# A change to a kernel

A Trainium2 kernel in raw Bass. Each change is traced through the code before it is run; then its result is given, and at the end why.

## The inputs

From the reference program:

~~~python
kernel_name = 'mk_gnn_preln_d4_gnn_r16_d17c29'
~~~

The reference program's inputs, by name, type and shape:

~~~text
x: float32 [6250, 256]
src: int32 [106250]
dst: int32 [106250]
edge_type_8: int32 [106250]
L0_gnn_Wq: float32 [256, 256]
L0_gnn_bq: float32 [256]
L0_gnn_Wk: float32 [256, 256]
L0_gnn_bk: float32 [256]
L0_gnn_Wv: float32 [256, 256]
L0_gnn_bv: float32 [256]
L1_gnn_W_in: float32 [256, 256]
L1_gnn_b_in: float32 [256]
L1_gnn_W_out: float32 [256, 256]
L1_gnn_b_out: float32 [256]
L1_gnn_W_ih: float32 [768, 512]
L1_gnn_b_ih: float32 [768]
L1_gnn_W_hh: float32 [768, 256]
L1_gnn_b_hh: float32 [768]
L2_gnn_weight: float32 [8, 256, 256]
L2_gnn_sl_w: float32 [256, 256]
L2_gnn_sl_b: float32 [256]
L3_gnn_W: float32 [256, 256]
L3_gnn_att_src: float32 [8, 32]
L3_gnn_att_dst: float32 [8, 32]
L3_gnn_bias: float32 [256]
L3_gnn_gamma: float32 [256]
L3_gnn_beta: float32 [256]
~~~

## The kernel

This version passes the check below. Parts that the changes do not touch are left out, as marked.

~~~python
from contextlib import ExitStack
import numpy as np
import concourse.bass as bass
from concourse import mybir
F32, I32, U8, BF16 = mybir.dt.float32, mybir.dt.int32, mybir.dt.uint8, mybir.dt.bfloat16
ALU, ACT, AX = mybir.AluOpType, mybir.ActivationFunctionType, mybir.AxisListType
DVE = mybir.EngineType.DVE
PE = mybir.EngineType.PE
P = 128
N, D, HEADS, DH, RELS, EDGES = 6250, 256, 8, 32, 8, 106250
TILES = 50
NP = TILES * P
COLS = 16 * -(-EDGES // (16 * P))
# ... lines 14 to 19 stand in the diff
SUMW = ACCW + HEADS
ROW = 2 * D + HEADS
BIG = 2.0 ** 126
HW = DH + 1
# ... lines 24 to 30 stand in the diff
    def bind(self, eng):
        self.eng = eng
        return self
    def enter(self, k, per):
        self.start = self.base + self.n
        self.per = per
        self.base, self.n = self.start + k * per, 0
    def leave(self, iters):
        assert self.n == self.per, f"{self.n} steps in an iteration, {self.per} were stated"
# ... lines 40 to 52 left out
def build(nc, ctx, a, out):
    def sb(name, shape, dt=F32):
        return ctx.enter_context(nc.sbuf_tensor(name, shape, dt))
    def sem(name):
        return ctx.enter_context(nc.semaphore(name))
    def dram(name, shape, dt=F32):
        return nc.dram_tensor(name, shape, dt).ap()
# ... lines 60 to 65 left out
    def tile_rows(table, t, width=None):
        return table[bass.ds(t * P, P), :] if width is None else table[bass.ds(t * P, P), 0:width]
# ... lines 68 to 70 left out
    h1_tab = dram("h1_tab", [NP, D])
    hw_tab = dram("hw_tab", [NP * RELS, D])
    xh_tab = dram("xh_tab", [NP, ACCW])
    x1_tab, x2_tab, xs_tab, x3_tab = (dram(n, [NP, D]) for n in ("x1_tab", "x2_tab", "xs_tab", "x3_tab"))
    acc = sb("acc", [P, TILES * SUMW])
    kh = sb("kh", [P, TILES * KHW])
    acc3 = acc[:, :].rearrange("p (t f) -> p t f", f=SUMW)
    kh3 = kh[:, :].rearrange("p (t f) -> p t f", f=KHW)
    rows = sb("rows", [P, RING, ROW])
    oh = sb("oh", [P, 2, GROUP, P])
    oht = sb("oht", [P, 2, GROUP, P])
# ... lines 82 to 89 left out
    src_i = sb("src_i", [P, SLOTS], I32)
    rel_i = sb("rel_i", [P, SLOTS], I32)
    dl = sb("dl", [P, SLOTS])
    last = sb("last", [P, SLOTS])
    shared = sb("shared", [P, SLOTS // GROUP * P], U8)
    links = shared[0:1, 0:2 * SLOTS]
    gb_out = shared[0:3, 2 * SLOTS:2 * SLOTS + 6 * D].bitcast(BF16)
    adst_at_i = shared[64:65, 4 * SLOTS:8 * SLOTS].bitcast(I32)
    tile_i = shared[64:65, 0:4 * SLOTS].bitcast(I32)
    out_at_i, acc_at_i, key_at_i = (shared[64:65, 4 * k * SLOTS:4 * (k + 1) * SLOTS].bitcast(I32) for k in (1, 2, 3))
    wts = sb("wts", [P, 22 * D])
    ident, iota_row = sb("ident", [P, P]), sb("iota_row", [P, P])
# ... lines 102 to 107 stand in the diff
    def landed(use):
        return 16 * (use + 2)
    waits = {e: sem(f"waits_{e}") for e in ("dve",)}
    def waited(eng, name):
        eng.sem_inc(waits[name], 1)
    def now(i, p, n=2):
        return n * i + p + n + 1
    def prev(i, p, n=2):
        return n * i + p + 1
    progs = {k: [] for k in ("sync", "gpsimd", "vector", "scalar", "tensor")}
    def stage_of(**parts):
        for k in progs:
            progs[k].append(parts.get(k))
    weights_sem = sem("weights")
    weights = [0]
    KEYS, EROWS = 1024, P * COLS // 1024
# ... lines 124 to 139 left out
    tcount = wts[:, 0:PROWS * PBLK]
    tile1_pad = wts[0:PROWS, 256:256 + PBLK]
    tile1_pad_i = small[0:PROWS, 16:16 + PBLK].bitcast(I32)
    n_i, rest_i, pad_i = (wts[0:PROWS, 288 + 16 * k:288 + 16 * k + PBLK].bitcast(I32) for k in range(3))
    pad_f = wts[0:PROWS, 336:336 + PBLK]
    part_f = wts[:, 352:353]
    part_i = wts[:, 353:354].bitcast(I32)
    PHASES = LAST_K - FIRST_K
    bit_i = wts[:, 360:360 + PHASES + 1].bitcast(I32)
    turn_i = wts[:, 376:376 + PHASES].bitcast(I32)
# ... lines 150 to 160 left out
    place0 = rows[0:3, :, :].rearrange("p r w -> p (r w)")
# ... lines 162 to 166 left out
    def const_sync(sp):
        for to, name in ((u_dst, "dst"), (u_src, "src"), (u_typ, "typ")):
            sp.dma_start(to, a[name].rearrange("p c -> (p c)").rearrange("(r k) -> r k", k=KEYS)).then_inc(loaded, 16)
# ... lines 170 to 173 left out
    def const_gpsimd(pool):
        g = nc.gpsimd
        for b in range(RING):
            pool.dma_start(oh[:, 0, b, 0:8] if b < GROUP else oh[:, 1, b - GROUP, 0:8],
                           a["x"][0:P, 0:8]).then_inc(ring[b], 16)
# ... lines 179 to 185 left out
        g.memset(ident[:, :], 0.0).then_inc(consts, 1)
        pool.wait_ge(consts, CONSTS - 1)
        g.affine_select(out=ident[:, :], in_=ident[:, :], compare_op=ALU.not_equal, fill=1.0,
                        base=0, pattern=[[-1, P]], channel_multiplier=1).then_inc(consts, 1)
        for b in range(RING):
            pool.wait_ge(ring[b], landed(-1))
# ... lines 192 to 210 left out
    def merge(c, to, of, d, flip=False, hi=None):
        v = nc.vector
        lo, hi = blocks(of, d)[:, :, 0], blocks(of, d)[:, :, 1] if hi is None else hi
        to_lo, to_hi = blocks(to, d)[:, :, 0], blocks(to, d)[:, :, 1]
# ... lines 215 to 220 left out
    def const_vector(dve):
# ... lines 222 to 262 left out
        at = 0
# ... lines 264 to 285 left out
        assert at == SORTED
# ... lines 287 to 292 left out
    def const_tensor(pe):
# ... lines 294 to 306 left out
        at = sum(range(1, FIRST_K + 1)) % 2
        for m in range(PHASES):
            for half, stages in enumerate((1, m + 1)):
                at = (at + stages) % 2
                pe.wait_ge(cols_ready, 2 * m + half + 1)
                for b in range(PBLK):
                    mm = t.transpose(ps_cols(half)[:, b * P:(b + 1) * P], keys[at][:, b * P:(b + 1) * P], ident[:, :])
# ... lines 314 to 333 left out
    ends_row = wts[0:1, 4500:4500 + SLOTS]
    last_node = wts[0:1, 2900:2900 + P]
    last_slot = wts[0:1, 3100:3100 + SLOTS]
    links2 = links.rearrange("p (s j) -> p s j", j=2)
    def reload_sync(sp):
        sp.wait_ge(flags_set, 1)
        for to, of in ((breaks_on, on16), (breaks_back, back16)):
            sp.dma_start(to.rearrange("(g s) e -> g s e", s=GROUP), of).then_inc(flags_out, 16)
# ... lines 342 to 345 left out
    def reload_vector(dve):
# ... lines 347 to 361 left out
        c.step(v.tensor_scalar(rel_i[:, :], slot_i, (1 << NODE_BIT) - 1, None, ALU.bitwise_and))
# ... lines 363 to 367 left out
        c.step(v.tensor_scalar(acc_at_i, tile_i, 4.0 * SUMW, float(ACC_AT), ALU.mult, ALU.add))
        c.step(v.tensor_scalar(key_at_i, tile_i, 4.0 * KHW, float(KH_AT), ALU.mult, ALU.add))
# ... lines 370 to 386 left out
    def reload_tensor(pe):
        def turn_blocks(bank, of):
            for s in range(GROUP):
                mm = nc.tensor.transpose(psum[:, bank + s // 4, (s % 4) * P:(s % 4 + 1) * P], of(s), ident[:, :])
# ... lines 391 to 395 left out
        for b in range(2):
            half = slice(b * SLOTS // 2, (b + 1) * SLOTS // 2)
            mm = nc.tensor.matmul(psum[0:1, b, 0:SLOTS // 2], ident[:, P - 1:P], ends_f[:, half], start=True, stop=True)
# ... lines 399 to 406 left out
    flat = rows[:, :, :].rearrange("p r w -> p (r w)")
    place = [0]
    def carve(*shape, part=P, of=flat):
        size = int(np.prod(shape))
        at = place[0]
        place[0] += 2 * size
        assert place[0] <= of.shape[1]
# ... lines 414 to 437 left out
    def stream(sp, lo, table, outputs, used):
        def load(i, p):
            sp.wait_ge(used, prev(i, p))
            sp.dma_start(xb[p], tile_rows(table, 2 * (i - lo) + p)).then_inc(x_in[p], 16)
        def step(i, p, more):
            if more:
                load(i + 1, p)
            outputs(i, p)
        load(lo, 0)
        load(lo, 1)
# ... lines 448 to 465 left out
    def turn(pe, i, p):
        pe.wait_ge(norm_ready, now(i, p))
        for k in range(2):
            mm = nc.tensor.transpose(psum[:, p, k * P:(k + 1) * P], nb[p][:, k * P:(k + 1) * P], ident[:, :])
# ... lines 470 to 473 left out
    def project(to, p, w, width, at, size, bias=None):
        for k in range(2):
            mm = nc.tensor.matmul(to, ht[p][:, k * P:(k + 1) * P], w[:, k * width + at:k * width + at + size],
                                  start=k == 0, stop=bias is None and k == 1)
        if bias is not None:
            mm = nc.tensor.matmul(to, ones16, bias, start=False, stop=True)
        return mm
    def load_weights(sp, *pairs):
        for to, of in pairs:
            sp.dma_start(to, of).then_inc(weights_sem, 16)
# ... lines 484 to 488 left out
    def l0_sync(sp):
        load_weights(sp, (wts[:, 0:2 * W0].rearrange("p (k n) -> p k n", k=2), kmajor(a["w0"], 2)))
        def outputs(i, p):
            sp.wait_ge(a_ready, now(i, p))
            sp.dma_start(tile_rows(qv_tab, 2 * i + p), qv[p]).then_inc(out_a[p], 16)
        def store_hots(first, to):
            for g in range(first, to):
                sp.wait_ge(hot_made, g + 1)
                sp.dma_start(hots[g * P:(g + 1) * P, :], hot_buf[g % HOTS]).then_inc(hots_out[g % HOTS], 16)
        def load(i, p):
            sp.wait_ge(b_ready, prev(i, p))
            sp.dma_start(xb[p], tile_rows(a["x"], 2 * i + p)).then_inc(x_in[p], 16)
        stored = 0
        load(0, 0)
        load(0, 1)
        for i in range(TI):
            for p in range(2):
                if i + 1 < TI:
                    load(i + 1, p)
# ... lines 508 to 559 left out
    def l0_tensor(pe):
        def step(i, p, ni, np_):
            pe.wait_ge(ht_ready, now(i, p))
            pe.wait_ge(a_ready, prev(i, p))
            project(psum[:, 2 + p, :], p, wts, W0, 0, 2 * D, brow[:, 0:2 * D]).then_inc(qv_ps, 1)
            if ni is not None:
                turn(pe, ni, np_)
            pe.wait_ge(dve_evac, prev(i, p))
            project(psum[:, 4 + p, 0:D], p, wts, W0, 2 * D, D, brow[:, 2 * D:3 * D]).then_inc(proj_ps, 1)
        pe.wait_ge(weights_sem, 16)
        turn(pe, 0, 0)
        tile_loop(pe, 0, step)
    HOTS = 6
    hot_made, hots_out = sem("hot_made"), [sem(f"hots_out{b}") for b in range(HOTS)]
    oht_flat = oht[:, :, :, :].rearrange("p h g e -> p (h g e)")
    hot_at = [oh[:, b // 2, 4 * (b % 2):4 * (b % 2) + 4].rearrange("p g e -> p (g e)") for b in range(4)]
# ... lines 576 to 586 stand in the diff
            skip_runtime_bounds_check_because="a minimum with TILES - 1 made them")
        return tiles
    def slot_places(engine, s0, count, of, start, each):
        _, places = nc.values_load_multi_w_load_instructions(
            of[0:1, bass.ds(s0, count)], engines=[engine], min_val=start, max_val=start + 4 * (TILES - 1) * each,
            skip_runtime_bounds_check_because="a minimum with TILES - 1 made the tiles that they are made of")
        return [p.with_bounds(min_val=start, max_val=start + 4 * (TILES - 1) * each, guaranteed_mod_val=start % 4,
                              out_of_modulus=4) - start for p in places]
    def acc_places(s0, count):
        return slot_places(DVE, s0, count, acc_at_i, ACC_AT, SUMW)
    def at_place(table, place, width):
        return table[:, :].bitcast(U8)[:, bass.ds(place, 4 * width)].bitcast(F32)
    def one_hots(dve, j, s0, h, to=oh, local=dl):
        if to is oh:
            dve.wait_ge(agg_done, prev(j, h * GROUP + GROUP - 1, RING))
        nc.vector.tensor_tensor(
# ... lines 603 to 612 stand in the diff
        to = at_place(sums, place, width)
        nc.vector.tensor_tensor(to, to, psum[:, banks[b % len(banks)], 0:width], ALU.add).then_inc(acc_done, 1)
    oht_ps, oht_sb, wide_ready = sem("oht_ps"), sem("oht_sb"), sem("wide_ready")
    inherit_ready = sem("inherit_ready")
    key_ps, pair_used = sem("key_ps"), sem("pair_used")
    score_ready, score_ps = sem("score_ready"), sem("score_ps")
    alpha_ready = sem("alpha_ready")
# ... lines 620 to 624 left out
    def keep_warm(bank, count):
        busy = ident[:, :].bitcast(BF16).unsqueeze(1).to_broadcast([P, 2, 2 * P])
        for _ in range(count):
            nc.tensor.matmul(bank, ones[:, :].bitcast(BF16)[:, 0:P], busy, start=True, stop=True)
    def dot_attention():
        banks = (1, 5, 6, 7)
        groups = [(j, h) for j in range(ITERS) for h in range(2)]
        vat = D
        dot_at = [0]
        def place_of(size, part=P, count=2):
            at = dot_at[0]
            dot_at[0] += count * size
            assert dot_at[0] <= 4000
            return [wts[0:part, at + k * size:at + (k + 1) * size] for k in range(count)]
# ... lines 639 to 662 left out
        def slot(j, h):
            return j * RING + h * GROUP
        def nth(j, h):
            return 2 * j + h + 1
        def group_rows(h):
            return rows[:, h * GROUP:(h + 1) * GROUP, :]
        def value_heads(h):
            return group_rows(h)[:, :, vat:vat + ACCW].rearrange("p s (h d) -> p s h d", d=HW)
        def on_gpsimd(pool):
            for j in range(ITERS):
                for b in range(RING):
                    s = j * RING + b
                    gather(pool, j, b, qv_tab, ROW, src_i[:, s:s + 1])
# ... lines 676 to 694 left out
        def places_of(j, h):
            return slot_places(PE, slot(j, h), GROUP, key_at_i, KH_AT, KHW)
# ... lines 697 to 703 left out
        def turn_scores(pe, j, h):
# ... lines 705 to 707 left out
            nc.tensor.matmul(ps_score, padded[h][:, GH:], ident[:, :], start=False, stop=True).then_inc(score_ps, 1)
# ... lines 709 to 719 left out
        def differences(pe, j, h):
            pe.wait_ge(across_ready, nth(j, h))
            nc.tensor.matmul(ps_diff, ident[:, :], score[h], start=True, stop=False)
            nc.tensor.matmul(ps_diff, across[h][0:GH], negated[0:GH], start=False, stop=True).then_inc(diff_ps, 1)
        def fall_of_node(pe, j, h):
            pe.wait_ge(wide_ready, nth(j, h))
            pe.wait_ge(oht_sb, min(now(j, h + 1), now(ITERS - 1, 1)))
            node = oh[0:1, h, 0]
            nc.tensor.matmul(ps_fall, node, by_link(bound[h])[:, :, 0], start=True, stop=False)
            nc.tensor.matmul(ps_fall, node, inherited[h], start=False, stop=True).then_inc(fall_ps, 1)
        def sums_of(pe, j, h, slots):
            pe.wait_ge(wide_ready, nth(j, h))
# ... lines 732 to 738 stand in the diff
            places = places_of(0, 0)
            for q in range(4):
                keys_of(pe, 0, 0, q, places)
            turn_hot(pe, 0, 1)
            turn_scores(pe, 0, 0)
            places = places_of(0, 1)
            keys_of(pe, 0, 1, 0, places)
# ... lines 746 to 777 left out
        def keep_turned(act, j, h):
            act.wait_ge(oht_ps, now(j, h))
            act.wait_ge(key_ps, prev(j, 4 * h + 3, 8))
            nc.scalar.copy(oht[:, h].rearrange("p g e -> p (g e)"), ps_turn).then_inc(oht_sb, 1)
        def widen(act, j, h):
            act.wait_ge(group_in[h], 48 * (j + 1))
            act.wait_ge(agg_done, prev(j, h * GROUP + GROUP - 1, RING))
            nc.scalar.copy(oh[:, h].rearrange("p g e -> p (g e)"),
# ... lines 786 to 827 left out
        def multiply_keys(dve, j, h, q):
            for b in range(2):
                dve.wait_ge(ring[h * GROUP + 2 * q + b], landed(j))
# ... lines 831 to 860 left out
        def lower_sums(dve, c, j, h, place):
            dve.wait_ge(alpha_ready, now(j, h))
            dve.wait_ge(acc_done, now(j, h * GROUP - 1, RING))
            acc0 = at_place(acc, place, ACCW).rearrange("p (h d) -> p h d", d=HW)
# ... lines 865 to 872 left out
        def add(dve, j, h, s, places):
            accumulate(dve, j, h * GROUP + s, places[s], ACCW, banks)
        def begin(dve, c):
# ... lines 876 to 883 left out
            c.step(v.tensor_copy(flipped, ident[:, ::-1]))
            c.step(v.tensor_copy(paired[:, 0::2], ident[:, GH:]))
            c.step(v.tensor_copy(paired[:, 1::2], ident[:, 0:GH]))
            c.step(v.tensor_scalar(negated, ident[:, 0:GH], -1.0, None, ALU.mult))
            c.then(v.tensor_copy(ident16, ident[:, :]))
            dve.sem_inc(begun, 1)
        def on_vector(dve):
# ... lines 891 to 926 left out
                if more:
                    scan_across(dve, c, *more)
                add(dve, j, h, 7, places)
                if later:
                    multiply_keys(dve, *later, 0)
                if more:
                    places = acc_places(slot(*more), GROUP)
# ... lines 934 to 942 stand in the diff
        edge_at = [0]
        def place_of(size, part=P, count=2):
            at = edge_at[0]
            edge_at[0] += count * size
            assert edge_at[0] <= wts.shape[1]
            return [wts[0:part, at + k * size:at + (k + 1) * size] for k in range(count)]
        LINK = 2 * GROUP
# ... lines 950 to 976 left out
        def summed(n):
            return RING + slots_before + n + 1
        def grouped(g):
            return 48 * (len(groups) // 2 + g // 2 + 1)
        def held(n):
            return flat[:, n % HELD * SUMW:(n % HELD + 1) * SUMW]
        def group_rows(g):
            at = g % THIRDS * GROUP * SUMW
            return flat[:, at:at + GROUP * SUMW].rearrange("p (s w) -> p s w", w=SUMW)
# ... lines 986 to 993 stand in the diff
            for n in range(SLOTS):
                if n >= HELD:
                    pool.wait_ge(agg_done, summed(n - HELD))
                nc.gpsimd.indirect_dma_start(held(n)[:, 0:ACCW], None, xh_tab,
                                             bass.IndirectOffsetOnAxis(src_i[:, n:n + 1], 0)).then_inc(row_in(n)[0], 16)
        def on_sync(sp):
            for g in groups:
# ... lines 1001 to 1019 left out
        def edge_scores(pe, g, places):
# ... lines 1021 to 1023 left out
            nc.tensor.matmul(ps_edge, ident[:, :], value_heads(g)[:, :, :, DH], start=True, stop=False)
            pe.wait_ge(oht_sb, done(g))
            for s in range(GROUP):
                node = adst.bitcast(U8)[:, bass.ds(places[s], 4 * ADSTW)].bitcast(BF16)[:, 1::2]
# ... lines 1028 to 1031 left out
        def turn_scores(pe, g):
# ... lines 1033 to 1035 left out
            nc.tensor.matmul(ps_score, padded[g % 2][:, GH:], ident[:, :], start=False, stop=True).then_inc(score_ps, 1)
# ... lines 1037 to 1044 left out
        def fall_of_node(pe, g):
            pe.wait_ge(wide_ready, nth(g))
            pe.wait_ge(oht_sb, done(min(g + 1, groups[-1])))
            node = oh[0:1, g % 2, 0]
            nc.tensor.matmul(ps_fall, node, by_link(bound[g % 2])[:, :, 0], start=True, stop=False)
            nc.tensor.matmul(ps_fall, node, inherited[g % 2], start=False, stop=True).then_inc(fall_ps, 1)
        def differences(pe, g):
            pe.wait_ge(across_ready, nth(g))
            nc.tensor.matmul(ps_diff, ident[:, :], score[g % 2], start=True, stop=False)
            nc.tensor.matmul(ps_diff, across[g % 2][0:GH], negated[0:GH], start=False, stop=True).then_inc(diff_ps, 1)
        def top_of_edges(pe, g):
            pe.wait_ge(alpha_ready, done(g))
            nc.tensor.matmul(ps_top, across[g % 2][0:GH], ident[0:GH, 0:GH], start=True, stop=True).then_inc(top_ps, 1)
        def sums_of(pe, g, slots):
            pe.wait_ge(wide_ready, nth(g))
            for s in slots:
# ... lines 1061 to 1063 left out
                pe.wait_ge(acc_done, summed(n - len(banks)))
                nc.tensor.matmul(psum[:, banks[n % len(banks)], 0:SUMW], oh[:, g % 2, s], held(n),
                                 start=True, stop=True).then_inc(agg_done, 1)
# ... lines 1067 to 1112 left out
        def widen(act, g):
            act.wait_ge(group_in[g % 2], grouped(g))
            if g >= 2:
                act.wait_ge(agg_done, summed((g - 1) * GROUP - 1))
            nc.scalar.copy(oh[:, g % 2].rearrange("p g e -> p (g e)"),
# ... lines 1118 to 1185 left out
        def keep_top(dve, c, g):
            dve.wait_ge(top_ps, g + 1)
            ends = last[:, g * GROUP:(g + 1) * GROUP].unsqueeze(2).to_broadcast([P, GROUP, HEADS])
            c.step(nc.vector.tensor_tensor(group_rows(g)[:, :, ACCW:SUMW], ps_top.rearrange("p (h s) -> p s h", s=GROUP),
                                           ends, ALU.mult))
        def lower_sums(dve, c, g, place):
            dve.wait_ge(alpha_ready, done(g))
            dve.wait_ge(acc_done, summed(g * GROUP - 1))
            acc0 = at_place(acc, place, ACCW).rearrange("p (h d) -> p h d", d=HW)
# ... lines 1195 to 1203 left out
        def add(dve, g, s, places):
            n = g * GROUP + s
            dve.wait_ge(agg_done, summed(n))
            dve.wait_ge(acc_done, summed(n - 1))
            to = at_place(acc, places[s], SUMW)
            nc.vector.tensor_tensor(to, to, psum[:, banks[n % len(banks)], 0:SUMW], ALU.add).then_inc(acc_done, 1)
        def begin(dve, c):
# ... lines 1211 to 1217 left out
            c.step(v.tensor_copy(flipped, ident[:, ::-1]))
            c.step(v.tensor_copy(paired[:, 0::2], ident[:, GH:]))
            c.step(v.tensor_copy(paired[:, 1::2], ident[:, 0:GH]))
            c.step(v.tensor_scalar(negated, ident[:, 0:GH], -1.0, None, ALU.mult))
            c.then(v.tensor_copy(ident16, ident[:, :]))
            dve.sem_inc(begun, 1)
            c.step(v.memset(acc[:, :], 0.0))
        def on_vector(dve):
# ... lines 1226 to 1232 left out
            for g in groups:
                more = g + 1 in groups
                if g % 2 == 0:
                    places = acc_places(g * GROUP, RING)
# ... lines 1237 to 1264 left out
    x1b = [row for _ in range(2) for row in carve(D)]
    x1_out = hots_out[0:4]
    def uses_of(k, before, buffers=4):
# ... lines 1268 to 1270 left out
    zinv_all = flat[:, 3200:3200 + TILES * HEADS].rearrange("p (t h) -> p t h", h=HEADS)
# ... lines 1272 to 1291 left out
    def l0e_sync(sp):
        def load(t):
            i, p = at_tile(t, 1)
            if t >= 2:
                sp.wait_ge(a_ready, prev(i, p))
            sp.dma_start(xb[p], tile_rows(a["x"], t)).then_inc(x_in[p], 16)
        def store_hidden(t):
            i, p = at_tile(t, 1)
            sp.wait_ge(b_ready, now(i, p))
            sp.dma_start(tile_rows(h1_tab, t), kh3[:, t:t + 1, 0:D].rearrange("p a f -> p (a f)")).then_inc(out_b[p], 16)
        load(0)
        load(1)
        for t in range(TILES):
            sp.wait_ge(a_ready, now(*at_tile(t, 1)))
            sp.dma_start(tile_rows(x1_tab, t), x1b[t % 4]).then_inc(x1_out[t % 4], 16)
            if t + 2 < TILES:
                load(t + 2)
# ... lines 1309 to 1315 left out
    def l0e_vector(dve):
        v, c = nc.vector, v_own.bind(dve)
        z = acc3[:, :, 0:ACCW].rearrange("p t (h d) -> p t h d", d=HW)[:, :, :, DH]
        spread, gather_stats, variance, inverse, normal = norm_steps(dve, c, x1b, 1)
        def scaled(t):
            if t >= 4:
                dve.wait_ge(x1_out[t % 4], x1_stored(t - 4))
            return c.step(v.tensor_tensor(
                by_head(x1b[t % 4]), heads_of(acc3[:, t:t + 1, 0:ACCW].rearrange("p a f -> p (a f)")),
# ... lines 1325 to 1350 left out
    assert place[0] <= 2624
    raw_ih = flat[:, 4224:4224 + 4 * W3D].rearrange("p (k n) -> p k n", k=4)
    raw_w = [flat[:, 4224 + 4 * W3D + 2 * D * w:4224 + 4 * W3D + 2 * D * (w + 1)] for w in range(2)]
    folded = wts[:, 2560:2560 + 4 * W3D].rearrange("p (k n) -> p k n", k=4)
    w_hh = oht_flat[:, 0:2 * W3D].rearrange("p (k n) -> p k n", k=2)
    gb_in = oht_flat[0:6, 2 * W3D:2 * W3D + 2 * D].bitcast(BF16)
    assert W3D == 3 * D
    bias_col = small[:, 24:28]
    bias_row, bias_add = wts[0:1, 0:10 * D], flat[0:1, 2624:2624 + 2 * D]
    bias_part = [flat[0:1, 4224 + k * 5 * D:4224 + (k + 1) * 5 * D].bitcast(BF16) for k in range(3)]
# ... lines 1361 to 1392 left out
    def l0e_tensor(pe):
        t = nc.tensor
        pe.wait_ge(fold_in, 11 * 16)
        for w in range(2):
            of = raw_w[w].rearrange("p (k n) -> p k n", k=2)
            for o in range(2):
                for k in range(2):
                    mm = t.transpose(psum[:, w, o * D + k * P:o * D + (k + 1) * P], of[:, k, o * P:(o + 1) * P],
                                     ident[:, :])
# ... lines 1402 to 1408 left out
        for w in range(2):
            pe.wait_ge(fold_kept, w + 1)
            for k in range(2):
                for n, (at, size) in enumerate(((0, 2 * D), (2 * D, D))):
                    use = 4 * w + 2 * k + n
                    if use >= 2:
                        pe.wait_ge(fold_sb, use - 1)
# ... lines 1416 to 1419 left out
    def l0e_scalar(act):
# ... lines 1421 to 1447 left out
        assert next(folding, "end") == "end"
    stage_of(gpsimd=l0e_gpsimd, sync=l0e_sync, vector=l0e_vector, scalar=l0e_scalar, tensor=l0e_tensor)
    K1 = ITERS
    out_src_i = wts[:, 512:512 + SLOTS].bitcast(I32)
    out_dl = wts[:, 512 + SLOTS:512 + 2 * SLOTS]
    ends_in, ones_set, by_source = sem("ends_in"), sem("ones_set"), sem("by_source")
    due = {}
    def sort_by_source(dve, c):
# ... lines 1456 to 1499 left out
        at = 0
# ... lines 1501 to 1530 left out
        assert at == SORTED
# ... lines 1532 to 1541 left out
        c.then(v.tensor_scalar(local_i, slot_i, NODE_BIT, 255, ALU.logical_shift_right, ALU.bitwise_and))
        c.step(v.tensor_copy(out_dl, local_i))
        c.then(v.tensor_scalar(out_at_i, tile1_s[64:65, :], -1.0, float(TILES - 1), ALU.add, ALU.min))
        c.then(v.tensor_scalar(out_at_i, out_at_i, 4.0 * KHW, float(KH_AT), ALU.mult, ALU.add))
        yield None
        for k in range(5):
            c.step(v.memset(kh3[:, 10 * k:10 * (k + 1), :], 0.0))
            yield None
# ... lines 1550 to 1559 stand in the diff
    h_in, part_out = [sem("h_in0"), sem("h_in1")], [sem("part_out0"), sem("part_out1")]
    half_ready, half_ps, half_sb = sem("half_ready"), sem("half_ps"), sem("half_sb")
    part_ps, part_sb = sem("part_ps"), sem("part_sb")
    EACH = SLOTS // TILES
    W2 = RELS * D + D
    w2_rows, b2_rows = acc[:, 0:2 * W2], acc[:, 2 * W2 + 2 * RELS * D:2 * W2 + 2 * RELS * D + D]
    hwb = [acc[:, 2 * W2 + p * RELS * D:2 * W2 + (p + 1) * RELS * D] for p in range(2)]
    xsb = [acc[:, 2 * W2 + 2 * RELS * D + (1 + p) * D:2 * W2 + 2 * RELS * D + (2 + p) * D] for p in range(2)]
    att_in = sem("att_in")
    def l1_sync(sp):
        for to, name in ((u_src, "src"), (u_dst, "dst")):
            sp.dma_start(to, a[name].rearrange("p c -> (p c)").rearrange("(r k) -> r k", k=KEYS)).then_inc(ends_in, 16)
        sp.wait_ge(pads_ready, 2)
# ... lines 1573 to 1589 stand in the diff
            sp.wait_ge(part_out[p], 16 * TI)
    def l1_gpsimd(pool):
        pool.wait_ge(ones_set, 1)
        for n in range(2 * SLOTS):
            s = n % SLOTS
# ... lines 1595 to 1601 stand in the diff
        def halve(t, phase):
            if t >= TILES:
                return
            p, total = t % 2, acc3[:, t:t + 1, 0:KHW].rearrange("p a f -> p (a f)")
            if phase == 0:
                if t >= 2:
                    dve.wait_ge(half_ps, t - 1)
                c.step(v.tensor_scalar_min(marks6[:, p, 3:6], total[:, D:].to_broadcast([P, 3]), 1.0))
                c.step(v.tensor_scalar_max(g_max[:, p:p + 1], total[:, D:], 1.0))
            if phase == 1:
                c.wait()
# ... lines 1613 to 1620 stand in the diff
        c.then(v.memset(acc[:, :], 0.0))
        sorting = sort_by_source(dve, c)
        for n in range(2 * SLOTS):
            j, b, s = K1 + n // RING, n % RING, n % SLOTS
            if b == 0:
                places = acc_places(s, RING) if n < SLOTS else slot_places(DVE, s, RING, out_at_i, KH_AT, KHW)
            accumulate(dve, j, b, places[b], KHW, *((IN_BANKS, acc) if n < SLOTS else (OUT_BANKS, kh)))
            after = n + GROUP
            if n % GROUP == 2 and n > GROUP and after < 2 * SLOTS:
                one_hots(dve, K1 + after // RING, after % SLOTS // RING * RING, after % RING // GROUP,
# ... lines 1631 to 1633 left out
            if n >= SLOTS:
                halve(*divmod(n - SLOTS, EACH))
        assert next(sorting, "end") == "end"
        dve.wait_ge(acc_done, now(K1 + 2 * ITERS - 1, RING - 1, RING))
    def l1_scalar(act):
# ... lines 1639 to 1642 left out
        for k in range(TILES):
            p = k % 2
            act.wait_ge(half_ps, k + 1)
            nc.scalar.copy(g_turned[p], psum[:, 0, :].rearrange("p (c f) -> p c f", f=D))
# ... lines 1647 to 1650 left out
            nc.scalar.copy(g_part[p][:, 0:2], psum[:, 2, :].rearrange("p (c f) -> p c f", f=D))
            nc.scalar.copy(g_part[p][:, 2:4], psum[:, 3, :].rearrange("p (c f) -> p c f", f=D)).then_inc(part_sb, 1)
    def l1_tensor(pe):
        t = nc.tensor
        def gates_of(k, phase):
            p = k % 2
            turned = [g_turned[p][:, b // 2, b % 2 * P:(b % 2 + 1) * P] for b in range(4)]
            weight = [folded[:, 0], folded[:, 1], w_hh[:, 0], w_hh[:, 1]]
            if phase == 4:
                pe.wait_ge(half_ready, k + 1)
# ... lines 1661 to 1670 stand in the diff
                    pe.wait_ge(half_sb, k + 1)
                    pe.wait_ge(part_sb, k)
                b = phase - 8
                t.matmul(psum[:, 2, :], turned[b], weight[b][:, 0:2 * D], start=b == 0, stop=False)
            elif phase == 12:
                t.matmul(psum[:, 2, :], marks_row[p], gb_in[:, 0:2 * D], start=False, stop=True)
                t.matmul(psum[:, 3, 0:D], turned[0], weight[0][:, 2 * D:], start=True, stop=False)
# ... lines 1678 to 1699 left out
        def turn_keys(n, at):
            pe.wait_ge(cols_ready, 2 * PHASES + n + 1)
            for b in range(PBLK):
                mm = t.transpose(ps_cols(n % 2)[:, b * P:(b + 1) * P], keys[at][:, b * P:(b + 1) * P], ident[:, :])
            mm.then_inc(cols_turned, 1)
        def turn_slots():
            pe.wait_ge(cols_ready, 4 * PHASES + 1)
            for s in range(GROUP):
                mm = t.transpose(psum[:, s // 4, (s % 4) * P:(s % 4 + 1) * P], sorted_f[:, s * P:(s + 1) * P], ident[:, :])
            mm.then_inc(slots_turned, 1)
        pe.wait_ge(ones_set, 1)
        for n in range(2 * SLOTS):
# ... lines 1712 to 1719 stand in the diff
            if what == "count":
                count(at)
            if what == "pads":
                count_pads()
            if what == "turn":
                turn_keys(*at)
            if what == "slots":
# ... lines 1727 to 1737 left out
        sem(n) for n in ("pre_ready", "base_ready", "gt_ps", "gt_sb", "gate_ps"))
    gate_sum, new_sum, gate_sb, new_ready, cand_ready, step_ready = (
        sem(n) for n in ("gate_sum", "new_sum", "gate_sb", "new_ready", "cand_ready", "step_ready"))
# ... lines 1741 to 1743 left out
    def mix_sync(sp):
        def load(t):
            i, p = at_tile(t)
            if t >= 2:
                sp.wait_ge(step_ready, t - 1)
                sp.wait_ge(base_ready, t - 1)
            sp.dma_start(gpart[p], tile_rows(part_tab, t)).then_inc(g_in[p], 16)
            sp.dma_start(gh[p], tile_rows(h1_tab, t)).then_inc(old_in[p], 16)
            if t >= 2:
                sp.wait_ge(xs_ready, t - 1)
                sp.wait_ge(norm_ready, prev(i, p))
            sp.dma_start(gx[p], tile_rows(x1_tab, t)).then_inc(x_in[p], 16)
        load(0)
        load(1)
        for t in range(TILES):
            i, p = at_tile(t)
            if t + 2 < TILES:
                load(t + 2)
            sp.wait_ge(chunk_act, ON_ACT * (t + 1))
            sp.wait_ge(a_ready, now(i, p))
            sp.dma_start(hw_tab[t * P * RELS:(t + 1) * P * RELS, :].rearrange("(n r) f -> n (r f)", r=RELS),
                         hwb[p]).then_inc(out_a[p], 16)
            sp.wait_ge(b_ready, now(i, p))
            sp.dma_start(tile_rows(xs_tab, t), xsb[p]).then_inc(out_b[p], 16)
# ... lines 1768 to 1789 left out
    def mix_vector(dve):
        v, c = nc.vector, v_own.bind(dve)
        def prepare(t):
# ... lines 1793 to 1795 left out
            c.step(v.tensor_scalar_min(marks3[p], other[:, D:KHW].to_broadcast([P, 3]), 1.0))
            c.then(v.tensor_scalar_max(cmax[p], other[:, D:KHW], 1.0))
# ... lines 1798 to 1864 left out
    def mix_tensor(pe):
        t_ = nc.tensor
        def turn_out(t):
# ... lines 1868 to 1874 left out
            for k in range(2):
                t_.transpose(ps_out[:, k * P:(k + 1) * P], gout[p][:, k * P:(k + 1) * P], ident[:, :])
            t_.matmul(ps_marks, marks3[p], ident[:, :], start=True, stop=True).then_inc(gt_ps, 1)
        def gates(t, to, at, size, freed):
# ... lines 1879 to 1882 left out
            for k in range(2):
                t_.matmul(to, gturned[p][:, k * P:(k + 1) * P], folded[:, 2 + k, at:at + size],
                          start=k == 0, stop=False)
            t_.matmul(to, marks3_row[p], gb_out[:, at:at + size], start=False, stop=True).then_inc(gate_ps, 1)
        def turn_norm(t):
# ... lines 1888 to 1890 left out
            for k in range(2):
                mm = t_.transpose(ps_norm[:, k * P:(k + 1) * P], nb[p][:, k * P:(k + 1) * P], ident[:, :])
# ... lines 1893 to 1898 left out
        for t in range(TILES):
# ... lines 1900 to 1908 left out
            for k, (at, size) in enumerate(CHUNKS):
                if t >= 1:
                    if k < ON_ACT:
                        pe.wait_ge(chunk_act, ON_ACT * (t - 1) + k + 1)
                    elif k == ON_ACT:
                        pe.wait_ge(a_ready, now(*at_tile(t - 1)))
                    else:
                        pe.wait_ge(b_ready, now(*at_tile(t - 1)))
# ... lines 1917 to 1922 stand in the diff
    att_both = bcast[:, 0:2 * D].rearrange("p (a f) -> p a f", a=2)
    folding = [wts[:, 2 * W3 + k * 2 * D:2 * W3 + (k + 1) * 2 * D].rearrange("p (a f) -> p a f", a=2) for k in range(2)]
    def l2_sync(sp):
        load_weights(sp, (w3_wide[:, :, 0:D], kmajor(a["w3"], 2)))
# ... lines 1927 to 1933 stand in the diff
        one_hots(dve, K2, 0, 1)
        c.then(nc.vector.memset(acc[:, :], 0.0))
        def fold_scores(k):
            w = w3_wide[:, k, 0:D].unsqueeze(1).to_broadcast([P, 2, D])
            c.then(nc.vector.tensor_tensor(folding[k], w, att_both, ALU.mult))
            c.step(nc.vector.tensor_reduce(w3_wide[:, k, D:].rearrange("p (a h) -> p a h", a=2),
                                           folding[k].rearrange("p a (h d) -> p a h d", d=DH), axis=AX.X, op=ALU.add))
        for n in range(SLOTS):
            j, b = K2 + n // RING, n % RING
            if b == 0:
                places = acc_places(n, RING)
            accumulate(dve, j, b, places[b], D, REL_BANKS)
            if n == 2 * RING + 4:
# ... lines 1947 to 1949 left out
            if n == 2 * RING + 12:
                fold_scores(1)
            after = n + GROUP
            if n % GROUP == 2 and n > GROUP and after < SLOTS:
                one_hots(dve, K2 + after // RING, after // RING * RING, after % RING // GROUP)
        dve.wait_ge(acc_done, now(K2 + ITERS - 1, RING - 1, RING))
    def l2_tensor(pe):
        for n in range(SLOTS):
# ... lines 1958 to 1965 stand in the diff
    xs4, x3b, xr = ([row for _ in range(2) for row in carve(n)] for n in (D, D, ACCW))
    xs_in, x3_out, xh_out = (*x_in, *h_in), (*out_b, *part_out), (*out_a, *hots_out[4:6])
    x_used = sem("x_used")
    def xs_landed(t):
        return 16 * ((3 * TI + 1 if t % 4 < 2 else TI) + t // 4 + 1)
    def x3_stored(t):
        return 16 * ((2 * TI + 1 if t % 4 < 2 else TI) + t // 4 + 1)
# ... lines 1973 to 1975 left out
    def l3_sync(sp):
        def load(t):
            if t >= 4:
                sp.wait_ge(x_used, t - 3)
            sp.dma_start(xs4[t % 4], tile_rows(xs_tab, t)).then_inc(xs_in[t % 4], 16)
        def store_rows(t):
            sp.wait_ge(act_evac, now(t // 2, t % 2))
            sp.dma_start(tile_rows(xh_tab, t), xr[t % 4]).then_inc(xh_out[t % 4], 16)
        for t in range(3):
            load(t)
        for t in range(TILES):
            if t + 3 < TILES:
                load(t + 3)
            sp.wait_ge(a_ready, now(*at_tile(t, 3)))
            sp.dma_start(tile_rows(x3_tab, t), x3b[t % 4]).then_inc(x3_out[t % 4], 16)
# ... lines 1991 to 1996 left out
    def l3_vector(dve):
        v, c = nc.vector, v_own.bind(dve)
        def sums(t):
# ... lines 2000 to 2002 left out
            v.scalar_tensor_tensor(x3b[t % 4], acc3[:, t:t + 1, 0:D].rearrange("p a f -> p (a f)"), rdeg[:, t:t + 1],
# ... lines 2004 to 2051 left out
    def l3_tensor(pe):
        pe.wait_ge(weights_sem, 16 + 32 + 16)
        turn(pe, *at_tile(0, 3))
        for t in range(TILES):
# ... lines 2056 to 2059 left out
            pe.wait_ge(act_evac, prev(t // 2, p))
# ... lines 2061 to 2065 left out
    NT, FXH, FX, SQ = FULL + 1, 4, 4, 4
    fxh = [flat[:, k * ACCW:(k + 1) * ACCW] for k in range(FXH)]
    fx = [flat[:, 1280 + k * D:1280 + (k + 1) * D] for k in range(FX)]
    sq = [flat[:, 3072 + k * D:3072 + (k + 1) * D] for k in range(SQ)]
    first_b = flat[:, 4352:4352 + D]
# ... lines 2071 to 2075 left out
    def total_of(t):
        return heads_of(acc3[0:count_of(t), t:t + 1, 0:ACCW].rearrange("p a f -> p (a f)"))
# ... lines 2078 to 2086 left out
        sem(n) for n in ("row_ready", "sq_used", "mean_ps", "sq_ready", "var_ps", "var_sb", "gain_ready"))
# ... lines 2088 to 2095 left out
    def final_vector(dve):
        v, c = nc.vector, v_own.bind(dve)
        z = acc3[:, :, 0:ACCW].rearrange("p t (h d) -> p t h d", d=HW)[:, :, :, DH]
        c.then(v.tensor_scalar(t8(by_edges), z, 0.0, -BIG, ALU.is_equal, ALU.mult))
        c.then(v.tensor_tensor(t8(by_edges), t8(by_edges), acc3[:, :, ACCW:SUMW], ALU.add))
# ... lines 2101 to 2150 left out
        def scale(t):
            row = fx[t % FX][0:count_of(t)]
            c.step(v.tensor_tensor(total_of(t), total_of(t), by_head(gain_b[0:count_of(t)]), ALU.mult))
            dve.wait_ge(f_in[t % FX], x_landed(t))
            return c.step(v.tensor_tensor(row, row, lift_b[0:count_of(t)], ALU.add))
        n = scale(0)
        for t in range(NT):
# ... lines 2158 to 2161 left out
            row = by_head(fx[t % FX][0:count_of(t)])
            v.tensor_tensor(row, row, total_of(t), ALU.add).then_inc(f_ready, 1)
# ... lines 2164 to 2187 left out
    def final_sync(sp):
        def rows_at(table, t):
            return table[t * P:t * P + count_of(t), :]
# ... lines 2191 to 2219 left out
    def start_vector(dve):
        give(dve, 2, var_ready, norm_ready, dve_evac, a_ready, b_ready, score_ready)
        give(dve, 8, pair_used, msg_ready)
        give(dve, RING, acc_done)
# ... lines 2224 to 2226 left out
    def start_tensor(pe):
# ... lines 2228 to 2230 left out
        give(pe, RING, agg_done)
# ... lines 2232 to 2257 left out
def kernel(**inputs):
# ... lines 2259 to 2261 left out
    def edges(name, fill):
        padded = np.full(P * COLS, fill, np.int32)
        padded[:EDGES] = g[name]
        return padded.reshape(P, COLS)
    x = np.zeros((NP, D), np.float32)
    x[:N] = g["x"]
    row = lambda *names: np.concatenate([g[n].reshape(-1) for n in names])[None]
    arrays = {
        "x": x, "src": edges("src", N), "dst": edges("dst", N), "typ": edges("edge_type_8", 0),
        "w0": np.concatenate([g["L0_gnn_Wq"], g["L0_gnn_Wv"], g["L0_gnn_Wk"]], 1),
        "b0": row("L0_gnn_bq", "L0_gnn_bv", "L0_gnn_bk"),
        "w_in": g["L1_gnn_W_in"].T, "w_out": g["L1_gnn_W_out"].T,
        "w_ih": g["L1_gnn_W_ih"].T, "w_hh": g["L1_gnn_W_hh"].T,
        "b1": row("L1_gnn_b_in", "L1_gnn_b_out", "L1_gnn_b_ih", "L1_gnn_b_hh"),
        "w2": np.concatenate([*g["L2_gnn_weight"], g["L2_gnn_sl_w"].T], 1), "b2": row("L2_gnn_sl_b"),
        "w3": g["L3_gnn_W"],
        "rows3": row("L3_gnn_att_src", "L3_gnn_att_dst", "L3_gnn_bias", "L3_gnn_gamma", "L3_gnn_beta"),
# ... lines 2279 to 2281 left out
    args = {k[3:]: nc.dram_tensor(k, v.shape, mybir.dt.from_np(v.dtype), kind="ExternalInput").ap()
# ... lines 2283 to 2287 left out
~~~

## The check

Each version is built for the chip and then run in the instruction-level simulator with its race detector on. The run must end, and the outputs must be finite and agree with the reference within bounds. A version can fail by a data race, a semaphore race, a deadlock, NaN or inf, wrong values, a read of memory that it has not written, or a refusal by the build. The simulator fills memory that was never written with NaN and refuses most reads of bytes that still belong to an earlier tile.

## Change 1, to the kernel above

~~~diff
--- before.py
+++ after.py
@@ -14,6 +14,7 @@
 SLOTS = 880
 GROUP = 8
 RING = 16
+HELD = 3 * GROUP
 ITERS = SLOTS // RING
 ACCW = D + HEADS
 KHW = D + 1
@@ -24,7 +25,7 @@
 MIDS = 4 * D
 ACC_AT = 16512
 KH_AT = ACC_AT + 4 * TILES * SUMW
-assert P * COLS + (TILES - 1) * (P - 1) < (SLOTS + 1) * P and SLOTS % RING == 0
+assert P * COLS + (TILES - 1) * (P - 1) < (SLOTS + 1) * P and SLOTS % RING == 0 and 3 * SLOTS % HELD == 0
 class Chain:
     def __init__(self, sem):
         self.sem, self.base, self.n = sem, 0, 0
@@ -102,6 +103,7 @@
     ones = sb("ones", [P, P])
     rdeg = sb("rdeg", [P, TILES])
     small = sb("small", [P, 64])
+    parts = sb("parts", [P, 4 * D])
     psum = ctx.enter_context(nc.psum_tensor("psum", [P, 8, 512], F32))
     stage = sem("stage")
     ring = [sem(f"ring{b}") for b in range(RING)]
@@ -576,11 +578,22 @@
     hot_buf = [ap.bitcast(BF16) for ap in (*hot_at, oht_flat[:, W0:W0 + 512], oht_flat[:, W0 + 512:W0 + 1024])]
     stage_of(sync=l0_sync, vector=l0_vector, scalar=l0_scalar, tensor=l0_tensor)
     oh_ready, agg_done, acc_done = sem("oh_ready"), sem("agg_done"), sem("acc_done")
-    def gather(pool, j, b, table, width, index, together=1):
-        if b % together == 0:
-            pool.wait_ge(agg_done, prev(j, b + together - 1, RING))
+    def gather(pool, j, b, table, width, index):
+        pool.wait_ge(agg_done, prev(j, b, RING))
         nc.gpsimd.indirect_dma_start(rows[:, b, 0:width], None, table,
                                      bass.IndirectOffsetOnAxis(index, 0)).then_inc(ring[b], 16)
+    more_ring = [sem(f"more_ring{b}") for b in range(HELD - RING)]
+    AT_ONCE = 4
+    def row_landed(m):
+        use, b = divmod(m, HELD)
+        return (ring[b], landed(ITERS + use)) if b < RING else (more_ring[b - RING], 16 * (use + 1))
+    def held_rows(width):
+        return flat[:, 0:HELD * width].rearrange("p (r w) -> p r w", w=width)
+    def gather_ahead(pool, m, to, table, index):
+        if m >= HELD and m % AT_ONCE == 0:
+            pool.wait_ge(agg_done, RING + SLOTS + m - HELD + AT_ONCE)
+        nc.gpsimd.indirect_dma_start(to, None, table,
+                                     bass.IndirectOffsetOnAxis(index, 0)).then_inc(row_landed(m)[0], 16)
     def slot_tiles(engine, s0, count=RING, of=tile_i):
         _, tiles = nc.values_load_multi_w_load_instructions(
             of[0:1, bass.ds(s0, count)], engines=[engine], min_val=0, max_val=TILES - 1,
@@ -603,10 +616,10 @@
             to[:, h], iota_row[:, :].unsqueeze(1).to_broadcast([P, GROUP, P]),
             local[:, bass.ds(s0 + h * GROUP, GROUP)].unsqueeze(2).to_broadcast([P, GROUP, P]),
             ALU.is_equal).then_inc(oh_ready, 1)
-    def aggregate(pe, j, b, at, width, banks=(6, 7)):
+    def aggregate(pe, j, b, row, banks=(6, 7)):
         pe.wait_ge(acc_done, now(j, b - len(banks), RING))
-        nc.tensor.matmul(psum[:, banks[b % len(banks)], 0:width], oh[:, b // GROUP, b % GROUP],
-                         rows[:, b, at:at + width], start=True, stop=True).then_inc(agg_done, 1)
+        nc.tensor.matmul(psum[:, banks[b % len(banks)], 0:row.shape[1]], oh[:, b // GROUP, b % GROUP], row,
+                         start=True, stop=True).then_inc(agg_done, 1)
     def accumulate(dve, j, b, place, width, banks=(6, 7), sums=acc):
         dve.wait_ge(agg_done, now(j, b, RING))
         dve.wait_ge(acc_done, now(j, b - 1, RING))
@@ -732,7 +745,7 @@
             for s in slots:
                 if s % 2 == 0:
                     pe.wait_ge(msg_ready, now(j, 4 * h + s // 2, 8))
-                aggregate(pe, j, h * GROUP + s, vat, ACCW, banks)
+                aggregate(pe, j, h * GROUP + s, rows[:, h * GROUP + s, vat:vat + ACCW], banks)
         def on_tensor(pe):
             pe.wait_ge(begun, 1)
             turn_hot(pe, 0, 0)
@@ -934,9 +947,8 @@
             dve.wait_ge(acc_done, now(ITERS - 1, RING - 1, RING))
         stage_of(sync=on_sync, gpsimd=on_gpsimd, tensor=on_tensor, scalar=on_scalar, vector=on_vector)
     edge_ps, top_ps = sem("edge_ps"), sem("top_ps")
-    more_ring = [sem(f"more_ring{b}") for b in range(GROUP)]
     def edge_attention():
-        THIRDS, HELD = 3, 3 * GROUP
+        THIRDS = HELD // GROUP
         groups = range(SLOTS // GROUP)
         banks = (1, 3, 5, 6, 7)
         before, slots_before = len(groups), 4 * SLOTS
@@ -986,8 +998,7 @@
         def value_heads(g):
             return group_rows(g)[:, :, 0:ACCW].rearrange("p s (h d) -> p s h d", d=HW)
         def row_in(n):
-            b = n % HELD
-            return (ring[b], landed(4 * ITERS + n // HELD)) if b < RING else (more_ring[b - RING], 16 * (n // HELD + 1))
+            return row_landed(3 * SLOTS + n)
         def by_link(ap):
             return ap.rearrange("p (h q) -> p h q", q=LINK)
         def on_gpsimd(pool):
@@ -1550,10 +1561,11 @@
         c.wait()
         dve.sem_inc(by_source, 1)
     part_tab = dram("part_tab", [NP, 4 * D])
-    spare = rows[:, :, 264:264 + D]
-    g_h, g_gin = spare[:, 0:2], spare[:, 2:4]
-    g_turned = [spare[:, 4 + 2 * p:6 + 2 * p] for p in range(2)]
-    g_part = [spare[:, 8 + 4 * p:12 + 4 * p] for p in range(2)]
+    l1_rows = held_rows(KHW + 3)
+    spare = flat[:, HELD * (KHW + 3):HELD * (KHW + 3) + 8 * D].rearrange("p (c f) -> p c f", f=D)
+    g_h = wts[:, 0:D]
+    g_turned = [spare[:, 2 * p:2 * p + 2] for p in range(2)]
+    g_part = [spare[:, 4:8], parts[:, :].rearrange("p (c f) -> p c f", f=D)]
     marks6 = small[:, 28:40].rearrange("p (q c) -> p q c", q=2)
     g_max = small[:, 40:42]
     marks_row = [wts[0:6, 2272 + 64 * p:2272 + 64 * (p + 1)].bitcast(BF16) for p in range(2)]
@@ -1573,17 +1585,17 @@
         sp.dma_start(keys_i[0][EROWS:P, :], pads.rearrange("r b j -> r (b j)")).then_inc(pads_in, 16)
         sp.wait_ge(pads_in, 32)
         def load(t):
-            if t >= 2:
-                sp.wait_ge(half_ps, t - 1)
-            sp.dma_start(g_h[:, t % 2], tile_rows(h1_tab, t)).then_inc(h_in[t % 2], 16)
+            if t > 0:
+                sp.wait_ge(half_ps, t)
+            sp.dma_start(g_h, tile_rows(h1_tab, t)).then_inc(h_in[t % 2], 16)
+        sp.wait_ge(by_source, 1)
         load(0)
-        load(1)
         for t in range(TILES):
+            if t + 1 < TILES:
+                load(t + 1)
             sp.wait_ge(part_sb, t + 1)
             sp.dma_start(tile_rows(part_tab, t).rearrange("p (c f) -> p c f", f=D), g_part[t % 2]).then_inc(
                 part_out[t % 2], 16)
-            if t + 2 < TILES:
-                load(t + 2)
         load_weights(sp, (w2_rows.rearrange("p (k n) -> p k n", k=2), kmajor(a["w2"], 2)),
                      (b2_rows, a["b2"].to_broadcast([P, D])))
         for p in range(2):
@@ -1595,7 +1607,7 @@
             if n == SLOTS:
                 pool.wait_ge(by_source, 1)
             index = src_i if n < SLOTS else out_src_i
-            gather(pool, K1 + n // RING, n % RING, h1_tab, D, index[:, s:s + 1], together=4)
+            gather_ahead(pool, n, l1_rows[:, n % HELD, 0:D], h1_tab, index[:, s:s + 1])
     IN_BANKS, OUT_BANKS, REL_BANKS = (6, 7), (6, 7), (4, 5, 6, 7)
     def l1_vector(dve):
         v, c = nc.vector, v_own.bind(dve)
@@ -1613,8 +1625,8 @@
                 c.step(v.reciprocal(rdeg[:, t:t + 1], g_max[:, p:p + 1]))
             if phase == 2:
                 c.wait()
-                v.tensor_scalar(g_gin[:, p], total[:, 0:D], rdeg[:, t:t + 1], None, ALU.mult).then_inc(half_ready, 1)
-        v.memset(rows[:, :, D:KHW], 1.0).then_inc(ones_set, 1)
+                v.tensor_scalar(total[:, 0:D], total[:, 0:D], rdeg[:, t:t + 1], None, ALU.mult).then_inc(half_ready, 1)
+        v.memset(l1_rows[:, :, D:KHW], 1.0).then_inc(ones_set, 1)
         c.step(v.memset(marks6, 1.0))
         one_hots(dve, K1, 0, 0)
         one_hots(dve, K1, 0, 1)
@@ -1661,10 +1673,10 @@
                 pe.wait_ge(h_in[p], 16 * (k // 2 + 1))
                 pe.wait_ge(half_sb, k)
                 for b in range(2):
-                    t.transpose(psum[:, 0, b * P:(b + 1) * P], g_gin[:, p, b * P:(b + 1) * P], ident[:, :])
+                    t.transpose(psum[:, 0, b * P:(b + 1) * P], acc3[:, k, b * P:(b + 1) * P], ident[:, :])
             elif phase == 5:
                 for b in range(2):
-                    t.transpose(psum[:, 0, D + b * P:D + (b + 1) * P], g_h[:, p, b * P:(b + 1) * P], ident[:, :])
+                    t.transpose(psum[:, 0, D + b * P:D + (b + 1) * P], g_h[:, b * P:(b + 1) * P], ident[:, :])
                 t.matmul(psum[0:6, 1, 0:P], marks6[:, p], ident[:, :], start=True, stop=True).then_inc(half_ps, 1)
             elif 8 <= phase < 12:
                 if phase == 8:
@@ -1712,8 +1724,8 @@
             j, b = K1 + n // RING, n % RING
             if n % GROUP == 0:
                 pe.wait_ge(oh_ready, 2 * (j - K1) + b // GROUP + 1)
-            pe.wait_ge(ring[b], landed(j))
-            aggregate(pe, j, b, 0, KHW, IN_BANKS if n < SLOTS else OUT_BANKS)
+            pe.wait_ge(*row_landed(n))
+            aggregate(pe, j, b, l1_rows[:, n % HELD, 0:KHW], IN_BANKS if n < SLOTS else OUT_BANKS)
             if n < SLOTS or (n - SLOTS) // EACH >= TILES or not gates_of(*divmod(n - SLOTS, EACH)):
                 keep_warm(psum[:, 5, :], 3)
             what, at = due.get(n - 1) or (None, None)
@@ -1917,6 +1929,7 @@
                 project(psum[:, 3 + k, 0:size], p, w2_rows, W2, at, size).then_inc(chunk_ps, 1)
     stage_of(sync=mix_sync, gpsimd=mix_gpsimd, vector=mix_vector, scalar=mix_scalar, tensor=mix_tensor)
     K2 = 3 * ITERS
+    l2_rows = held_rows(SUMW)
     W3 = D + 2 * HEADS
     w3_rows = wts[:, 0:2 * W3]
     w3_wide = w3_rows.rearrange("p (k n) -> p k n", k=2)
@@ -1927,7 +1940,8 @@
         sp.dma_start(bcast, a["rows3"].to_broadcast([P, 5 * D])).then_inc(att_in, 16)
     def l2_gpsimd(pool):
         for n in range(SLOTS):
-            gather(pool, K2 + n // RING, n % RING, hw_tab, D, rel_i[:, n:n + 1], together=4)
+            m = 2 * SLOTS + n
+            gather_ahead(pool, m, l2_rows[:, m % HELD, 0:D], hw_tab, rel_i[:, n:n + 1])
     def l2_vector(dve):
         c = v_own.bind(dve)
         one_hots(dve, K2, 0, 0)
@@ -1958,8 +1972,9 @@
             j, b = K2 + n // RING, n % RING
             if n % GROUP == 0:
                 pe.wait_ge(oh_ready, 2 * (j - K1) + b // GROUP + 1)
-            pe.wait_ge(ring[b], landed(j))
-            aggregate(pe, j, b, 0, D, REL_BANKS)
+            m = 2 * SLOTS + n
+            pe.wait_ge(*row_landed(m))
+            aggregate(pe, j, b, l2_rows[:, m % HELD, 0:D], REL_BANKS)
             keep_warm(psum[:, 0, :], 3)
     stage_of(sync=l2_sync, gpsimd=l2_gpsimd, vector=l2_vector, tensor=l2_tensor)
     place[0] = common_end
~~~

### Trace

1. The hunks in order.
 - Constants: `HELD = 24`, plus an assert `3 * SLOTS % HELD == 0`.
 - `parts`: a new SBUF tensor [P, 4*D], 4096 B per partition.
 - `gather` loses `together`. `more_ring` (8 semaphores) moves up. `row_landed`, `held_rows` and `gather_ahead` are new.
 - `aggregate` takes a row AP. The attention caller passes `rows[:, h*GROUP+s, vat:vat+ACCW]`.
 - Edge attention: `row_in(n)` becomes `row_landed(3*SLOTS+n)`.
 - L1 buffers: `l1_rows` has pitch 260. `spare`, `g_turned` and `g_part` move, `g_h` moves to `wts[:, 0:D]`, and `g_gin` goes.
 - l1_sync: one `g_h` buffer, a `by_source` wait, and a reordered load.
 - L1 gathers, ones memset, in-place scaling, transposes and aggregation follow the new buffers.
 - L2: `l2_rows` has pitch 272, with matching gathers and waits.

2. Constants and shapes. 3*880 = 2640 = 110*24, so the assert holds. `flat` has 16*520 = 8320 columns. `l1_rows` takes 24*260 = 6240. `spare` runs from 6240 to 6240+2048 = 8288, inside 8320. `l2_rows` takes 24*272 = 6528. `g_turned` uses chunks 0..3 and `g_part[0]` chunks 4..7, so they are disjoint. `g_part[1]` is `parts`, viewed as [P,4,256] like the other. `flat` and `landed` are defined before their users.

3. Space. Scratch and head up to `ACC_AT`: 16512. acc 54400, kh 51400, rows 33280, oh and oht 16384, four slot tables 14080, shared 14080, wts 22528. ident and iota 1024, ones 512, rdeg 200, small 256. The sum is 224656, and with `parts` 228752. The limit is about 224 KiB, which leaves about 600 B before padding of 51400 and 200 to multiples of 32 (48 B). Lines 82 to 89 are left out and could hold another allocation. `bcast` has 5*D columns, 5120 B, and would already overflow the old total (224656+5120 = 229776), so it must be an alias. What else lies in those lines is not decided here. The printed total fits.
 `parts` comes after acc and kh, so the fixed `ACC_AT` and `KH_AT` do not shift.

4. Ring counts. The constant stage leaves 16 on each ring, and L0 adds 55 uses, ending at `landed(54)` = 16*56 = 896. L1 m=0: `row_landed(0)` = ring[0], `landed(55)` = 912, which is the next increment. m=16: more_ring[0], 16, its first use. m=24: ring[0], 928. L1 and L2 together make 2640 gathers, 110 per semaphore. m=1760: divmod = (73, 8), so ring[8] at `landed(128)`. This is the 74th use after L0, and 16*56+16*74 = 2080 = 16*130, equal.
 Edge n=0: m=2640, use 110, ring[0] at `landed(165)`; 56+110+1 = 167 = 165+2, equal. more_ring there expects 16*111 after 110 uses, equal. `4*ITERS` in the old expression counted 220 uses per ring and has been replaced. Whether an omitted line still waits on a ring at an old count is not visible.

5. Reuse of gathered rows. agg_done starts at RING = 16 and gains 880 in L0, giving 896. At m=24 the wait is 16+880+24-24+4 = 900, so slots 0..3 are aggregated, exactly the rows of m=24..27. At m=28 it is 904. The last L1 batch, m=1756, waits 2632, covering slots 1732..1735. Is a batch of four ever started without its wait? 880 is a multiple of 4 and so is 1760, so the L1 halves and L2 all begin on m%4 == 0.
 PE aggregates a slot only after its full count has landed, so a semaphore never has two gathers in flight. The Trainium skill's DMA page warns of two DMAs sharing one semaphore; this wait closes that.
 PE runs 24 ahead at most. It needs slots 0..3 to release m=24..27, and those are issued unconditionally, so there is no cycle.

6. The first 24 gathers have no agg_done wait. Could L0 or l0e still use these bytes? `pool.wait_ge(ones_set, 1)` stands first. The increment is on the DVE memset of the 24 ones columns, following l0e_vector. The old gather waits for j = K1 were met by L0's aggregations alone, so l0e's uses of flat were kept off by the stage change, whose lines are omitted. L1 gathers `h1_tab`, written by l0e's stores, so that ordering is needed by both versions.
 For L2, m=1760 waits 2636, while 16+880+1760 = 2656 is reached at the end of L1. The pitch changes from 260 to 272, so a new row overlaps other old rows, and mix carves the same area. `hw_tab` is completed only by mix, so l2 must start after it, again at the omitted stage change.

7. Ones column. The memset writes columns 256 of each 260-wide row. Gathers write 0:256, PE reads 0:257, and PE waits `ones_set`. The `spare` writes begin at 6240; the last row read ends at 23*260+257 = 6237. L2 reads only 0:256 of each row, all gathered. No unwritten bytes are read.

8. `g_h` in `wts[:, 0:256]`. `tcount` lies there during the sort by source. `sp.wait_ge(by_source, 1)` precedes `load(0)`, and the increment comes after `c.wait()` at the end of the sort. `out_src_i` begins at 512, `out_dl` ends at 2272, marks at 2400, `folded` starts at 2560. None overlaps 0:256. Can the new wait stall the sort? The sync work printed for the sort (ends, pads) stands before the wait, and gpsimd also needs `by_source` before n = 880, while the first use of `g_h` is at n = 884. No cycle.

9. Single-buffer trips. t=0: `load(0)` goes to h_in[0] = 16. In the loop `load(1)` waits half_ps ≥ 1, set by the last matmul of phase 5 of tile 0, after both reads of `g_h`. The Trainium skill's TensorE page states that matmuls complete in program order, so that increment covers the transposes. Next comes part_sb ≥ 1 and store 0.
 t=1: `load(2)` waits half_ps ≥ 2, which needs h_in[1] ≥ 16 from `load(1)`, already issued. Tile 25: h_in[1] ≥ 16*13, the thirteenth odd load. Last: `load(49)` waits half_ps ≥ 49, then part_sb 49, then 50. half_ps t+1 always precedes part_sb t+1, so placing the load before the store cannot lock. h_in still ends at 25 uses each, matching `TI` in `xs_landed`.

10. In-place scaling on acc. Phase 2 of tile t writes `total[:, 0:D]` after `c.wait()`, which covers rdeg. All writes to acc by accumulation end at n=879; `accumulate` at n=880 waits for the previous acc_done, before any halving. Later accumulations go to kh. Source and destination are the same elements, not a shifted overlap, so the VectorE page's warning on partial overlap in 2-port mode does not bite. Column D, the count, is untouched.
 PE reads `acc3[:, k, 0:256]` after half_ready ≥ k+1. The next writer is the `w2_rows` load, issued after part_sb ≥ 50, which follows every transpose through half_ps and scalar. `hwb` and `xsb` in acc belong to mix. No overlap in time remains.

11. Operands. Both transposes take fp32 [128,128] SBUF blocks. `row.shape[1]` is 264 in L0, 257 in L1 and 256 in L2, within one bank. Banks and acc_done waits are unchanged. L0's `gather` with together=1 waited `prev(j, b, RING)` before too.

12. Weighing. No fault is found in the printed code. The riskiest new access is the DMA into `wts[:, 0:256]` over sort scratch; `sp.wait_ge(by_source, 1)` closes it at the start and `sp.wait_ge(half_ps, t)` between tiles. The residual risk is the about 550 B left in SBUF against lines 82 to 89, then an omitted ring count. The forecast is a pass.

Verdict before the run: it passes the check (chance of passing: 82 in 100).

### Result

The version passed the check. It also gave the right result on a Trainium2 chip.

## Why change 1 passed

A near version produced NaN or inf:

~~~text
NonfiniteError: oht has 2 nan elements, 0.13020833333333331%
~~~

From that version to this one:

~~~diff
--- before.py
+++ after.py
@@ -1564,5 +1564,5 @@
     l1_rows = held_rows(KHW + 3)
     spare = flat[:, HELD * (KHW + 3):HELD * (KHW + 3) + 8 * D].rearrange("p (c f) -> p c f", f=D)
-    g_h = [oht_flat[:, 7 * D:8 * D], wts[:, 0:D]]
+    g_h = wts[:, 0:D]
     g_turned = [spare[:, 2 * p:2 * p + 2] for p in range(2)]
     g_part = [spare[:, 4:8], parts[:, :].rearrange("p (c f) -> p c f", f=D)]
@@ -1586,16 +1586,15 @@
         sp.wait_ge(pads_in, 32)
         def load(t):
-            if t >= 2:
-                sp.wait_ge(half_ps, t - 1)
-            sp.dma_start(g_h[t % 2], tile_rows(h1_tab, t)).then_inc(h_in[t % 2], 16)
+            if t > 0:
+                sp.wait_ge(half_ps, t)
+            sp.dma_start(g_h, tile_rows(h1_tab, t)).then_inc(h_in[t % 2], 16)
+        sp.wait_ge(by_source, 1)
         load(0)
-        sp.wait_ge(by_source, 1)
-        load(1)
         for t in range(TILES):
+            if t + 1 < TILES:
+                load(t + 1)
             sp.wait_ge(part_sb, t + 1)
             sp.dma_start(tile_rows(part_tab, t).rearrange("p (c f) -> p c f", f=D), g_part[t % 2]).then_inc(
                 part_out[t % 2], 16)
-            if t + 2 < TILES:
-                load(t + 2)
         load_weights(sp, (w2_rows.rearrange("p (k n) -> p k n", k=2), kmajor(a["w2"], 2)),
                      (b2_rows, a["b2"].to_broadcast([P, D])))
@@ -1678,5 +1677,5 @@
             elif phase == 5:
                 for b in range(2):
-                    t.transpose(psum[:, 0, D + b * P:D + (b + 1) * P], g_h[p][:, b * P:(b + 1) * P], ident[:, :])
+                    t.transpose(psum[:, 0, D + b * P:D + (b + 1) * P], g_h[:, b * P:(b + 1) * P], ident[:, :])
                 t.matmul(psum[0:6, 1, 0:P], marks6[:, p], ident[:, :], start=True, stop=True).then_inc(half_ps, 1)
             elif 8 <= phase < 12:
~~~

The easiest place to break is where the hidden-row buffer lies. In this version `g_h = wts[:, 0:D]`, clear of `out_src_i`, `out_dl`, the marks rows and `folded`. `sp.wait_ge(by_source, 1)` holds the first load until the sort scratch there is finished, and `sp.wait_ge(half_ps, t)` holds each later load until the previous tile has been transposed.

The near version kept two buffers, one of them `oht_flat[:, 7 * D:8 * D]`, columns 1792 to 2047. `w_hh` fills columns 0 to 1535. `gb_in = oht_flat[0:6, 2 * W3D:2 * W3D + 2 * D].bitcast(BF16)` fills columns 1536 to 2047 of partitions 0 to 5. The load therefore replaced the second half of the bf16 gate rows, entries 512 to 1023, with fp32 hidden rows. The low half of an fp32 word, read as bf16, can be a NaN.

The message fits. Two elements at 0.1302 % mean an operand of 1536 elements, which is 6 by 256: the last-gate slice of `gb_in`. The matmul that reads it is likely in the left-out phases. The deciding rule comes from the code: bytes under a live name must not be reused. Giving up the second buffer removes the overlap, and its cost is the tighter load order.

The trace in hindsight. The forecast was right. Step 8 decided it, with step 9 for reuse of the buffer; neither mentions `gb_in`, which the new placement avoids.

Step 5 is false in "PE runs 24 ahead at most": the Pool gathers run ahead of PE, up to 24 slots. Step 8 is false in "the first use of `g_h` is at n = 884": phase 4 there waits on `h_in` and transposes acc, while `g_h` is read in phase 5, n = 885.

The byte sum in step 3 recounts to 228752. Steps 3, 4 and 6 leaned on left-out lines; the pass settles that the build found space, and that ring counts and stage changes held in this run.

To carry over. When a buffer is moved into spare columns of a shared tensor, list every alias of those columns, bitcast views on few partitions included, and check that each is dead from the first write on.
